# A change to a kernel

A Trainium2 kernel in raw Bass. Each change is traced through the code before it is run; then its result is given, and at the end why.

## The inputs

From the reference program:

~~~python
kernel_name = 'mk_gps_d2_gnn_r16_e8c618'
~~~

The reference program's inputs, by name, type and shape:

~~~text
x: float32 [3125, 256]
src: int32 [100000]
dst: int32 [100000]
edge_type_64: int32 [100000]
edge_weight: float32 [100000]
edge_weight_n2: float32 [100000]
L0_gnn_query_emb: float32 [256]
L0_gnn_Wq: float32 [256, 256]
L0_gnn_bq: float32 [256]
L0_gnn_Wk: float32 [256, 256]
L0_gnn_bk: float32 [256]
L0_gnn_Wv: float32 [256, 256]
L0_gnn_bv: float32 [256]
L0_gnn_rel_w: float32 [64, 64]
L0_gnn_Wo: float32 [256, 256]
L0_gnn_bo: float32 [256]
L0_gnn_gamma: float32 [256]
L0_gnn_beta: float32 [256]
L0_mix_Wq: float32 [4, 256, 256]
L0_mix_Wk: float32 [4, 256, 256]
L0_mix_Wv: float32 [4, 256, 256]
L0_mix_Wo: float32 [4, 256, 256]
L0_mix_bo: float32 [4, 256]
L0_mix_ln1_g: float32 [4, 256]
L0_mix_ln1_b: float32 [4, 256]
L0_mix_W1: float32 [4, 256, 1024]
L0_mix_b1: float32 [4, 1024]
L0_mix_W2: float32 [4, 1024, 256]
L0_mix_b2: float32 [4, 256]
L0_mix_ln2_g: float32 [4, 256]
L0_mix_ln2_b: float32 [4, 256]
L0_ffn_gate_w: float32 [256, 16]
L0_ffn_gate_b: float32 [16]
L0_ffn_w1: float32 [16, 256, 512]
L0_ffn_w2: float32 [16, 256, 512]
L0_ffn_w3: float32 [16, 512, 256]
L1_gnn_gamma: float32 [256]
L1_gnn_beta: float32 [256]
L1_gnn_W_in: float32 [256, 256]
L1_gnn_b_in: float32 [256]
L1_gnn_W_out: float32 [256, 256]
L1_gnn_b_out: float32 [256]
L1_gnn_W_x2i: float32 [512, 512]
L1_gnn_b_x2i: float32 [512]
L1_gnn_W_h2h: float32 [256, 512]
L1_mix_Wqkv: float32 [1536, 256]
L1_mix_Wout: float32 [256, 512]
L1_mix_bout: float32 [256]
L1_ffn_attention_mask: float32 [8, 1, 1, 256]
L1_ffn_wr: float32 [256, 1]
L1_ffn_br: float32 [1]
L1_ffn_w1: float32 [256, 1024]
L1_ffn_b1: float32 [1024]
L1_ffn_w2: float32 [1024, 256]
L1_ffn_b2: float32 [256]
~~~

## The kernel

This version passes the check below. Parts that the changes do not touch are left out, as marked.

~~~python
import struct
import concourse.bass as bass
from concourse import mybir
from contextlib import ExitStack
F32 = mybir.dt.float32
BF16 = mybir.dt.bfloat16
I32 = mybir.dt.int32
ALU = mybir.AluOpType
ACT = mybir.ActivationFunctionType
AX = mybir.AxisListType
ds = bass.ds
N = 3125
D = 256
P = 128
NT = -(-N // P)
TAIL = N - (NT - 1) * P
NU = 4
E = 100000
EP = 125
EC = E // EP
LAYERS = 4
# ... lines 22 to 28 stand in the diff
NP = NT * P
CELLS = NP * NP
# ... lines 31 to 33 left out
HEADS, HD, NREL = 4, 64, 64
NX, HX, TOP = 16, 512, 2
# ... lines 36 to 38 left out
def need(eng, sem, value):
    if not isinstance(value, int) or value > 0:
        eng.wait_ge(sem, value)
def steps(eng, count, unroll, lag, step, peel=1):
    for u in range(peel * unroll):
        step(u // unroll, u % unroll)
    with eng.Fori(peel, count // unroll) as i:
        for u in range(unroll):
            step(i, u)
    for u in range(count % unroll + lag):
        step(count // unroll, u)
def tile(i, u, k, unroll, count):
    t, r = i * unroll + (u - k), (u - k) % unroll
    return not isinstance(t, int) or 0 <= t < count, t, r
def uses(i, u, k, unroll, ring):
    v = u - k
    return (i + v // unroll) * (unroll // ring) + (v % unroll) // ring
def at(t):
    return ds(t, 1)
class LinAtt:
# ... lines 59 to 63 left out
        sb = lambda name, shape, dt=F32: k.sb(c, "l_" + name, shape, dt)
# ... lines 65 to 100 left out
    def on_dve(self, dve, T, q, u):
# ... lines 102 to 116 left out
        if (q, u) == (3, 0):
            dve.wait_ge(self.s_sq, T + 1)
            dve.tensor_reduce(va[:, :], self.SQ[:, :, :].rearrange("p j (h d) -> p (j h) d", h=LH), AX.X, ALU.add).then_inc(self.s_va, 1)
# ... lines 120 to 132 left out
    def on_act(self, act, T, q):
# ... lines 134 to 139 left out
        if q == 3:
            act.wait_ge(self.s_va, T + 1)
            act.activation(self.va[:, :], self.va[:, :], ACT.Sqrt, scale=1.0 / self.LD, bias=self.k.eps[:, :]).then_inc(self.s_sd, 1)
# ... lines 143 to 160 left out
    def finish_dve(self, dve):
        chunks = lambda x: x.rearrange("p (c n) -> p c n", c=2)
        dve.wait_ge(self.s_bd, 1)
        dve.tensor_tensor(self.CD[:, :, :], self.DOT[:, :].rearrange("p (c n) -> p c n", c=self.LC),
                          self.bd[:, :].unsqueeze(1).to_broadcast([P, self.LC, P]), ALU.mult).then_inc(self.s_cd, 1)
# ... lines 166 to 184 left out
        for ch in range(2):
# ... lines 186 to 188 left out
class Kernel:
# ... lines 190 to 193 left out
    def sb(self, ctx, name, shape, dt=F32):
        return ctx.enter_context(self.nc.sbuf_tensor(name, shape, dt))
# ... lines 196 to 265 left out
    def norm_x(self):
        nc, a, XN, RES = self.nc, self.a, self.XN, self.RES
        z_tail, s_in, s_st, s_sd, s_xn = (self.sem(f"x_{x}") for x in ("z", "in", "st", "sd", "xn"))
        with ExitStack() as c:
            X = self.sb(c, "x_X", [P, NT, D])
            st = self.sb(c, "x_stats", [P, NT, 6])
            mean, rstd = self.sb(c, "x_mean", [P, NT]), self.sb(c, "x_rstd", [P, NT])
            with nc.Block() as block:
                @block.sync
                def _(sp):
                    sp.wait_ge(z_tail, 1)
                    sp.dma_start(X[:, 0:NT - 1, :], a["x"][0:(NT - 1) * P, :].rearrange("(t p) d -> p t d", p=P)).then_inc(s_in, 16)
                    sp.dma_start(X[0:TAIL, NT - 1, :], a["x"][(NT - 1) * P:N, :]).then_inc(s_in, 16)
                @block.vector
                def _(dve):
                    dve.memset(X[:, NT - 1, :], 0.0).then_inc(z_tail, 1)
# ... lines 282 to 293 left out
                def _(act):
                    act.wait_ge(s_st, 1)
                    act.activation(rstd[:, :], rstd[:, :], ACT.Sqrt, bias=self.eps[:, :]).then_inc(s_sd, 1)
# ... lines 297 to 302 left out
    def sort_edges(self):
# ... lines 304 to 311 left out
        HC = 50
# ... lines 313 to 317 left out
        with ExitStack() as c:
# ... lines 319 to 321 left out
            CF, CROW = self.CELL, sb("crow", [P, 2, 4 * P])
# ... lines 323 to 340 left out
            with nc.Block() as block:
                @block.sync
                def _(sp):
                    for dst, x in ((DI, "dst"), (SI, "src"), (TI, "edge_type_64")):
                        sp.dma_start(dst[0:EP, 0:EC], a[x].rearrange("(p e) -> p e", p=EP)).then_inc(s_in, 16)
# ... lines 346 to 574 left out
    def place_pairs(self, pool, count):
        for _ in range(count):
            if self.placed < EC:
                i = self.placed
                need(pool, self.s_sc, 16 * i)
                pool.indirect_dma_start(self.pairs, bass.IndirectOffsetOnAxis(self.FARC[:, i:i + 1].bitcast(I32), 0),
                                        self.REC[:, i, 0:4].bitcast(F32), None, compute_op=ALU.add).then_inc(self.s_sc, 16)
                self.placed += 1
    def project(self):
# ... lines 584 to 589 left out
        with ExitStack() as c:
            W = self.sb(c, "p_W", [P, 2, 3 * D])
            bias = self.sb(c, "p_bias", [P, 3, D])
# ... lines 593 to 607 left out
                    def step(i, u):
                        on, t, r = tile(i, u, 1, NU, NT)
                        if on:
                            sp.wait_ge(s_kv, t + 1)
                            sp.dma_start(self.kv_tab[ds(t * P, P), :].rearrange("p (j d) -> p j d", j=2), kv[:, r % 2, :, :]).then_inc(s_out[r % 2], 16)
# ... lines 613 to 646 left out
                    def step(i, u):
                        on, t, r = tile(i, u, 0, NU, NT)
                        if on:
                            b = r % 2
                            act.wait_ge(s_tr, t + 1)
                            need(act, s_mm, t - 1)
                            act.activation(rowT[:, b, 0, :], pt[b][:, 0, :], ACT.Identity, bias=q01[:, 0:1])
                            act.activation(rowT[:, b, 1, :], pt[b][:, 1, :], ACT.Identity, bias=q01[:, 1:2]).then_inc(s_tt, 1)
# ... lines 655 to 679 left out
    def att_rows(self, keep):
# ... lines 681 to 689 left out
        with ExitStack() as c:
# ... lines 691 to 704 left out
            sums = [x[:, 0:HEADS * (HD + 1)] for x in pa]
# ... lines 706 to 711 left out
                    def step(i, u):
                        on, t, r = tile(i, u, 0, UB, RB)
                        if on and r % HB2 == 0:
                            h = r // HB2
                            need(sp, s_q, t - HB2)
                            sp.dma_start(dlb[:, h, :, :], self.dl_tab[ds(t * P, HB2 * P)].partition_broadcast(P)).then_inc(s_bc[h], 16)
                            sp.dma_start(tyb[:, h, :, :], self.ty_tab[ds(t * (ROW * P), HB2 * ROW * P)].partition_broadcast(NREL)).then_inc(s_bc[h], 16)
                        on, t, r = tile(i, u, 6, UB, RB)
                        if on:
                            sp.wait_ge(s_ev, t + 1)
                            sp.dma_start(self.row_tab[ds(t * P, P), :], arow[:, r, :]).then_inc(s_out[r], 16)
# ... lines 723 to 852 left out
    def att_nodes(self):
# ... lines 854 to 861 left out
        NR = SW // ROW
        with ExitStack() as c:
            sb = lambda name, shape, dt=F32: self.sb(c, "n_" + name, shape, dt)
            AR, oh = sb("AR", [P, 2, UB, HW]), sb("oh", [P, UB, P])
            MT, SCN = sb("MT", [P, HEADS, NR]), sb("SCN", [P, 2, HEADS, NR])
# ... lines 867 to 869 left out
            W = sb("W", [P, RB, HEADS])
# ... lines 871 to 875 left out
            with nc.Block() as block:
                @block.sync
                def _(sp):
                    def step(i, u):
                        on, t, r = tile(i, u, 0, 2 * UB, RB)
                        if on and r % UB == 0:
                            need(sp, s_pv, t - UB)
                            sp.dma_start(AR[:, r // UB, :, :], self.row_tab[ds(t * P, UB * P), :].rearrange("(t p) d -> p t d", p=P)).then_inc(s_ld[r // UB], 16)
                    steps(sp, RB, 2 * UB, 0, step)
                @block.gpsimd
                def _(pool):
                    self.place_pairs(pool, 15)
                    pool.wait_ge(s_w, 1)
                    def step(i, u):
                        on, t, r = tile(i, u, 0, 2 * UB, RB)
                        if on:
                            if r % UB == 0:
                                pool.wait_ge(s_ld[r // UB], i * 16 + 16)
                            x = AR[:, r // UB, r % UB, :].rearrange("p (h d) -> p h d", h=HEADS)
                            pool.tensor_tensor(x, x, W[:, at(t), :].squeeze(1).unsqueeze(2).to_broadcast([P, HEADS, HD + 1]), ALU.mult).then_inc(s_sc, 1)
# ... lines 896 to 898 left out
                def _(dve):
# ... lines 900 to 941 left out
                    dve.tensor_tensor(MT[:, :, :], SCN[:, 0, :, :], SCN[:, 1, :, :], ALU.max).then_inc(s_top, 1)
# ... lines 943 to 950 left out
                    def step(i, u):
# ... lines 952 to 954 left out
                        if on:
                            need(dve, s_pv, t - (UB - 1))
                            dve.tensor_scalar(oh[:, r % UB, :], self.iota_t[:, 0:P], self.DLC[:, at(t)], None, ALU.is_equal).then_inc(s_oh, 1)
# ... lines 958 to 996 left out
                    def step(i, u):
                        on, t, r = tile(i, u, 1, 2 * UB, RB)
                        if on:
                            pe.wait_ge(s_oh, t + 1)
                            pe.wait_ge(s_sc, t + 1)
                            need(pe, s_acc, t - 1)
                            pe.matmul(pv[r % 2], oh[:, r % UB, :], AR[:, r // UB, r % UB, :], start=True, stop=True).then_inc(s_pv, 1)
                    steps(pe, RB, 2 * UB, 1, step)
    def att_out(self):
# ... lines 1006 to 1011 left out
        with ExitStack() as c:
            sb = lambda name, shape, dt=F32: self.sb(c, "o_" + name, shape, dt)
            pb = lambda name, shape, dt=F32: self.pb(c, "o_" + name, shape, dt)
            X, VS = sb("X", [P, NT, D]), sb("VS", [P, NT, D])
# ... lines 1016 to 1022 left out
            with nc.Block() as block:
                @block.sync
                def _(sp):
                    sp.dma_start(W[:, :, :], a["L0_gnn_Wo"].rearrange("(c p) f -> p c f", p=P)).then_inc(s_in, 16)
                    for j, x in enumerate(("bo", "gamma", "beta")):
                        sp.dma_start(vec[:, j, :], a[f"L0_gnn_{x}"].partition_broadcast(P)).then_inc(s_in, 16)
                    sp.dma_start(VS[:, :, :], self.kv_tab[:, D:].rearrange("(t p) d -> p t d", p=P)).then_inc(s_in, 16)
                    sp.wait_ge(s_x, 1)
                    sp.dma_start(X[:, 0:NT - 1, :], a["x"][0:(NT - 1) * P, :].rearrange("(t p) d -> p t d", p=P)).then_inc(s_x, 16)
                    sp.dma_start(X[0:TAIL, NT - 1, :], a["x"][(NT - 1) * P:N, :]).then_inc(s_x, 16)
                @block.gpsimd
                def _(pool):
# ... lines 1035 to 1039 left out
                    with pool.Fori(0, NT) as t:
                        pool.tensor_tensor(RES[:, at(t), :], RES[:, at(t), :], X[:, at(t), :], ALU.add).then_inc(s_xr, 1)
                    self.place_pairs(pool, 22)
                @block.vector
                def _(dve):
                    dve.memset(X[:, NT - 1, :], 0.0).then_inc(s_x, 1)
# ... lines 1046 to 1084 left out
                def _(act):
                    def step(i, u):
                        on, t, r = tile(i, u, 0, NU, NT)
                        if on:
                            b = r % 2
                            act.wait_ge(s_tr, t + 1)
                            need(act, s_mm, t - 1)
                            act.activation(rowT[:, b, :, :], pt[b][:, :, :], ACT.Copy).then_inc(s_tt, 1)
                    steps(act, NT, NU, 0, step)
                    act.wait_ge(s_st, 1)
                    act.activation(rstd[:, :], rstd[:, :], ACT.Sqrt, bias=self.eps[:, :]).then_inc(s_sd, 1)
# ... lines 1096 to 1115 left out
    def mix0(self):
        nc, a, H = self.nc, self.a, self.RES
        MH, MD, FF, FC, GT = 8, 32, 1024, 8, 5
        SCALE = MD ** -0.25
        NG, GH = NT // GT, GT * P // 2
        n = self.sem
        names = ("w", "wf", "st", "sd", "row", "tr", "tt", "mm", "qk", "v", "cm", "cmt", "dg", "cmb", "kd", "ek", "cx", "cn", "ct", "ctt", "m", "ms",
                 "qd", "qe", "qr", "qtr", "qt", "y", "h", "st2", "sd2", "frow", "ftr", "ftt", "u", "gel", "fy", "fh",
                 "c0", "c1", "dE", "dP", "dV")
        S = {x: n("m_" + x) for x in names}
        s = lambda x: S[x]
        with ExitStack() as c:
# ... lines 1128 to 1130 left out
            g1, b1, g2, b2, bf = (sb(x, [P, k]) for x, k in (("g1", 2), ("b1", 2), ("g2", 2), ("b2", 2), ("bf", FC)))
# ... lines 1132 to 1134 left out
            QK = sb("QK", [P, NT, 2 * D])
# ... lines 1136 to 1142 left out
            flat = VX[:, :, :, :].rearrange("p t c n -> p (t c n)")
            W1 = flat[:, 0:2 * FF].rearrange("p (c f) -> p c f", c=2)
# ... lines 1145 to 1160 stand in the diff
                @block.gpsimd
                def _(pool):
# ... lines 1163 to 1171 left out
                        dve.bn_stats(st[:, at(t), :], H[:, at(t), :])
            for layer in range(LAYERS):
# ... lines 1174 to 1180 stand in the diff
                            self.place_pairs(pool, 1)
                    @block.sync
                    def _(sp):
                        w = lambda x: a["L0_mix_" + x]
                        for j, x in enumerate(("Wq", "Wk", "Wv")):
                            sp.dma_start(Wqkv[:, :, j * D:(j + 1) * D], w(x)[at(layer), :, :].squeeze(0).rearrange("(c p) f -> p c f", p=P)).then_inc(s("w"), 16)
                        for dst, x in ((g1, "ln1_g"), (b1, "ln1_b"), (g2, "ln2_g"), (b2, "ln2_b"), (bf, "b1")):
                            sp.dma_start(dst[:, :], w(x)[at(layer), :].squeeze(0).rearrange("(c p) -> p c", p=P)).then_inc(s("w"), 16)
# ... lines 1189 to 1201 stand in the diff
                        self.finish_stats(dve, st, mean[:, :], rstd[:, :], NT).then_inc(s("st"), 1)
                        dve.memset(CM[:, :], -BIG)
# ... lines 1204 to 1208 left out
                        def step(i, u):
                            on, t, r = tile(i, u, 0, NU, NT)
                            if on:
# ... lines 1212 to 1217 stand in the diff
                                dve.tensor_copy(VX[:, at(t), :, 0:P], pv[r % 2].rearrange("p (c n) -> p c n", c=2)).then_inc(s("v"), 1)
                                rows = slice(0, TAIL if isinstance(t, int) and t == NT - 1 else P)
# ... lines 1220 to 1225 stand in the diff
                        dve.drain()
# ... lines 1227 to 1230 left out
                        dve.tensor_copy(CMB[:, :], banks[2][:, 0:D])
                        dve.drain()
                        def step(i, u):
                            on, t, r = tile(i, u, 0, NU, NT)
                            if on:
                                need(dve, s("ek"), t - 1)
                                dve.tensor_tensor(KD[:, r % 2, :], QK[:, at(t), D:], CMB[:, :], ALU.subtract).then_inc(s("kd"), 1)
                                dve.tensor_tensor(H[:, at(t), :], H[:, at(t), :], brow[:, 0, :], ALU.add)
# ... lines 1239 to 1249 left out
                        dve.tensor_copy(M[:, :, :], banks[2][:, :].rearrange("p (c n) -> p c n", c=2)).then_inc(s("ms"), 1)
                        def step(i, u):
                            on, t, r = tile(i, u, 1, NU, NT)
                            if on:
                                b = r % 2
                                dve.wait_ge(s("qe"), t + 1)
                                dve.tensor_reduce(qs[:, b, :], mh(QE[:, b, :]), AX.X, ALU.add)
                            on0, t0, r0 = tile(i, u, 0, NU, NT)
                            if on0:
                                b0 = r0 % 2
                                need(dve, s("qe"), t0 - 1)
                                dve.tensor_reduce(qm[:, b0, :], mh(QK[:, at(t0), 0:D].squeeze(1)), AX.X, ALU.max)
# ... lines 1262 to 1264 left out
                            if on0:
                                dve.tensor_tensor(mh(QD[:, b0, :]), mh(QK[:, at(t0), 0:D].squeeze(1)), qm[:, b0, :].unsqueeze(2).to_broadcast([P, MH, MD]), ALU.subtract).then_inc(s("qd"), 1)
                            dve.drain()
                            if on:
                                dve.tensor_tensor(mh(QE[:, b, :]), mh(QE[:, b, :]), qs[:, b, :].unsqueeze(2).to_broadcast([P, MH, MD]), ALU.mult).then_inc(s("qr"), 1)
# ... lines 1270 to 1277 left out
                        self.finish_stats(dve, st, mean[:, :], rstd[:, :], NT).then_inc(s("st2"), 1)
# ... lines 1279 to 1295 stand in the diff
                                if on:
                                    for j in range(GT):
                                        t = g * GT + j
                                        if k == 0:
                                            need(dve, s("ftr"), t - 1 if j else t)
                                            dve.tensor_scalar(row[:, j % 2, :], H[:, at(t), :], mean[:, at(t)], rstd[:, at(t)],
                                                              ALU.subtract, ALU.mult).then_inc(s("frow"), 1)
# ... lines 1303 to 1318 stand in the diff
                        act.activation(rstd[:, :], rstd[:, :], ACT.Sqrt, bias=self.eps[:, :]).then_inc(s("sd"), 1)
                        act.wait_ge(s("w"), WALL)
                        def step(i, u):
                            on, t, r = tile(i, u, 0, NU, NT)
                            if on:
# ... lines 1324 to 1326 left out
                                for ch in range(2):
                                    last = act.activation(rowT[:, b, ch, :], pt[b][:, ch, :], ACT.Identity, scale=g1[:, ch:ch + 1], bias=b1[:, ch:ch + 1])
                                last.then_inc(s("tt"), 1)
                            on, t, r = tile(i, u, 1, NU, NT)
                            if on:
                                act.wait_ge(s("mm"), t + 1)
                                act.activation(QK[:, at(t), :], pqk[r % 2][:, :], ACT.Copy).then_inc(s("qk"), 1)
                        steps(act, NT, NU, 1, step)
                        def step(i, u):
                            on, t, r = tile(i, u, 0, NU, NT)
                            if on:
                                act.wait_ge(s("kd"), t + 1)
                                need(act, s("cx"), t - 1)
                                act.activation(EK[:, r % 2, :], KD[:, r % 2, :], ACT.Exp, scale=SCALE).then_inc(s("ek"), 1)
                        steps(act, NT, NU, 0, step)
                        def step(i, u):
                            on, t, r = tile(i, u, 0, NU, NT)
                            if on:
                                act.wait_ge(s("qd"), t + 1)
                                need(act, s("qtr"), t - 1)
                                act.activation(QE[:, r % 2, :], QD[:, r % 2, :], ACT.Exp, scale=SCALE).then_inc(s("qe"), 1)
                            on, t, r = tile(i, u, 2, NU, NT)
                            if on:
                                act.wait_ge(s("qtr"), t + 1)
                                need(act, s("y"), t - 1)
                                act.activation(rowT[:, r % 2, :, :], pt[r % 2], ACT.Copy).then_inc(s("qt"), 1)
                        steps(act, NT, NU, 2, step)
                        act.wait_ge(s("st2"), 1)
                        act.activation(rstd[:, :], rstd[:, :], ACT.Sqrt, bias=self.eps[:, :]).then_inc(s("sd2"), 1)
                        def step(i, u):
                            on, g, _ = tile(i, u, 0, 1, NG)
                            if on:
                                need(act, s("u"), g * (2 * FC))
                                for j in range(GT):
                                    t = g * GT + j
                                    act.wait_ge(s("ftr"), t + 1)
                                    for ch in range(2):
                                        last = act.activation(hT[:, ch, j * P:(j + 1) * P], pt[j % 2][:, ch, :], ACT.Identity, scale=g2[:, ch:ch + 1], bias=b2[:, ch:ch + 1])
                                    last.then_inc(s("ftt"), 1)
                                need(act, s("fy"), g * GT)
# ... lines 1367 to 1375 stand in the diff
                        def step(i, u):
                            on, t, r = tile(i, u, 0, NU, NT)
# ... lines 1378 to 1384 left out
                            if on:
# ... lines 1386 to 1389 left out
                                for ch in range(2):
                                    pe.matmul(pqk[b][:, :], rowT[:, b, ch, :], Wqkv[:, ch, 0:2 * D], start=ch == 0, stop=ch == 1)
# ... lines 1392 to 1400 stand in the diff
                        pe.matmul(banks[2][:, 0:D], self.ones[:, :], dg[:, :, :], start=True, stop=True).then_inc(s("cmb"), 1)
                        def step(i, u):
                            on, t, r = tile(i, u, 0, NU, NT)
                            if on:
                                pe.wait_ge(s("ek"), t + 1)
                                first, final = isinstance(t, int) and t == 0, isinstance(t, int) and t == NT - 1
                                rows = slice(0, TAIL if final else P)
                                for ch in range(2):
                                    last = pe.matmul(pcx[ch], EK[rows, r % 2, ch * P:(ch + 1) * P], VX[rows, at(t), ch, :], start=first, stop=final)
                                last.then_inc(s("cx"), 1)
# ... lines 1411 to 1416 left out
                        for ch in range(2):
                            last = pe.matmul(banks[2][:, ch * D:(ch + 1) * D], CT[:, ch, :], Wo[:, ch, :], start=True, stop=True)
# ... lines 1419 to 1440 left out
                        def step(i, u):
                            on, g, _ = tile(i, u, 0, 1, NG)
# ... lines 1443 to 1449 left out
                            on, g1_, _ = tile(i, u, 1, 1, NG)
                            if on:
                                pe.wait_ge(s("gel"), (g1_ + 1) * (2 * FC))
                                for j in range(GT):
                                    t = g1_ * GT + j
                                    need(pe, s("fh"), t - 1 if j else t)
# ... lines 1456 to 1478 stand in the diff
                        for x in names:
                            pool.sem_clear(S[x])
    def norm_rows(self, which):
        nc, XN, RES = self.nc, self.XN, self.RES
        s_st, s_sd = self.sem(which + "_st"), self.sem(which + "_sd")
        with ExitStack() as c:
            st = self.sb(c, which + "_stats", [P, NT, 6])
            mean, rstd = self.sb(c, which + "_mean", [P, NT]), self.sb(c, which + "_rstd", [P, NT])
            with nc.Block() as block:
# ... lines 1488 to 1499 left out
                def _(act):
                    act.wait_ge(s_st, 1)
                    act.activation(rstd[:, :], rstd[:, :], ACT.Sqrt, bias=self.eps[:, :]).then_inc(s_sd, 1)
    def route(self, ctx, xs_tab):
        nc, a, XN = self.nc, self.a, self.XN
        n = self.sem
        self.SLOT = SLOT = self.sb(ctx, "SLOT", [P, NT, 2], I32)
        self.GATE = GATE = self.sb(ctx, "GATE", [P, NT, 2])
        self.XTILE = XTILE = self.sb(ctx, "XTILE", [1, XT], I32)
# ... lines 1509 to 1511 left out
        with ExitStack() as c:
# ... lines 1513 to 1520 left out
            te, ti, tb = sb("te", [P, NX]), sb("ti", [P, NX], I32), sb("tb", [P, NX])
# ... lines 1522 to 1529 left out
            with nc.Block() as block:
                @block.sync
                def _(sp):
                    sp.dma_start(gw[:, :, :], a["L0_ffn_gate_w"].rearrange("(c p) f -> p c f", p=P)).then_inc(s_in, 16)
                    sp.dma_start(gb[:, :], a["L0_ffn_gate_b"].partition_broadcast(P)).then_inc(s_in, 16)
# ... lines 1535 to 1538 left out
                def _(dve):
# ... lines 1540 to 1542 left out
                    def step(i, u):
                        on, t, r = tile(i, u, 0, NU, NT)
                        if on:
                            need(dve, s_tr, t - 1)
                            dve.tensor_copy(row[:, r % 2, :], XN[:, at(t), :]).then_inc(s_row, 1)
                        on, t, r = tile(i, u, 2, NU, NT)
                        if on:
                            dve.wait_ge(s_mm, t + 1)
                            dve.tensor_tensor(LG[:, at(t), :], pl[r % 2][:, :], gb[:, :], ALU.add).then_inc(s_lg, 1)
# ... lines 1552 to 1603 left out
                    dve.tensor_tensor(TMP[:, :, :], TMP[:, :, :], tb[:, :].unsqueeze(1).to_broadcast([P, NT, NX]), ALU.add)
                    dve.drain()
                    for j, oh in enumerate((OH1, OH2)):
                        dve.tensor_tensor(FIRST[:, :, :], TMP[:, :, :], oh[:, :, :], ALU.mult)
                        dve.drain()
                        dve.tensor_reduce(sf[:, :], FIRST[:, :, :], AX.X, ALU.add)
# ... lines 1610 to 1615 left out
                    def step(i, u):
                        on, t, r = tile(i, u, 0, NU, NT)
                        if on:
                            act.wait_ge(s_tr, t + 1)
                            need(act, s_mm, t - 1)
                            act.activation(rowT[:, r % 2, :, :], pt[r % 2][:, :, :], ACT.Copy).then_inc(s_tt, 1)
# ... lines 1622 to 1625 left out
                def _(pe):
# ... lines 1627 to 1644 left out
                    pe.wait_ge(s_oh, 1)
                    pe.matmul(ppf[:, :, :], self.lower[:, :], OH[:, :, :], start=True, stop=True)
                    pe.matmul(ptot[:, :, :], self.ones[:, :], OH[:, :, :], start=True, stop=True).then_inc(s_pf, 1)
                @block.gpsimd
                def _(pool):
                    pool.wait_ge(s_slot, 1)
                    pool.wait_ge(s_z, 1 + 16 * (XT // 8))
                    def step(i, u):
                        on, t, r = tile(i, u, 0, NU, NT)
                        if on:
                            rows = TAIL if isinstance(t, int) and t == NT - 1 else P
                            need(pool, s_sc[r], i * 32)
                            pool.tensor_copy(srow[:, r, :], XN[:, at(t), :]).then_inc(s_cp, 1)
                            pool.tensor_copy(sidx[:, r, :], SLOT[:, at(t), :].squeeze(1)).then_inc(s_cp, 1)
                            pool.wait_ge(s_cp, t * 2 + 2)
                            for j in range(2):
                                pool.sem_inc(s_turn, 1)
                                pool.indirect_dma_start(xs_tab, bass.IndirectOffsetOnAxis(sidx[0:rows, r, j:j + 1], 0), srow[0:rows, r, :], None).then_inc(s_sc[r], 16)
                    steps(pool, NT, NU, 0, step)
                    for r in range(NU):
                        pool.wait_ge(s_sc[r], 32 * ((NT + NU - 1 - r) // NU))
    def experts(self, xs_tab, ys_tab):
        nc, a, XTILE = self.nc, self.a, self.XTILE
        n = self.sem
        HC = HX // P
# ... lines 1670 to 1672 left out
        XU = 4
        with ExitStack() as c:
# ... lines 1675 to 1677 left out
            W1, W2, W3 = sb("W1", [P, XU, 2, HX]), sb("W2", [P, XU, 2, HX]), sb("W3", [P, XU, HC, D])
# ... lines 1679 to 1683 left out
            with nc.Block() as block:
                @block.sync
                def _(sp):
                    regs = [sp.alloc_register(f"e_x{j}") for j in range(XU)]
                    ex = [None]
                    def step(i, u):
                        if u % XU == 0 and (not isinstance(i, int) or i < XT // XU):
                            sp.load(regs, XTILE[0:1, ds(i * XU, XU)])
                            ex[0] = [sp.snap(g, min_val=0, max_val=NX - 1) for g in regs]
                        on, t, r = tile(i, u, 0, XU, XT)
                        if on:
                            e = ex[0][r]
                            need(sp, s_tr, t - 3)
                            sp.dma_start(XS[:, r, :], xs_tab[ds(t * P, P), :]).then_inc(s_x[r], 16)
                            need(sp, s_h, t - 3)
                            sp.dma_start(W1[:, r, :, :], a["L0_ffn_w1"][at(e), :, :].squeeze(0).rearrange("(c p) f -> p c f", p=P)).then_inc(s_w[r], 16)
                            sp.dma_start(W2[:, r, :, :], a["L0_ffn_w2"][at(e), :, :].squeeze(0).rearrange("(c p) f -> p c f", p=P)).then_inc(s_w[r], 16)
                            need(sp, s_y, t - 3)
                            sp.dma_start(W3[:, r, :, :], a["L0_ffn_w3"][at(e), :, :].squeeze(0).rearrange("(c p) f -> p c f", p=P)).then_inc(s_w3[r], 16)
                    steps(sp, XT, XU, 0, step)
                @block.gpsimd
                def _(pool):
                    self.place_pairs(pool, 100)
# ... lines 1707 to 1723 left out
                def _(act):
                    def step(i, u):
# ... lines 1726 to 1741 left out
                        if on:
                            act.wait_ge(s_ys, t + 1)
                            act.dma_start(ys_tab[ds(t * P, P), :], ys[:, r % 2, :]).then_inc(s_out[r % 2], 16)
# ... lines 1745 to 1783 left out
    def combine(self, ys_tab):
# ... lines 1785 to 1788 left out
        with ExitStack() as c:
            Y, idx = self.sb(c, "c_Y", [P, 4, 2, D]), self.sb(c, "c_idx", [P, 4, 2], I32)
            with nc.Block() as block:
                @block.gpsimd
                def _(pool):
                    def step(i, u):
                        on, t, r = tile(i, u, 0, NU, NT)
                        if on:
                            need(pool, s_used, t - 3)
                            need(pool, s_got[r], i * 32)
                            pool.tensor_copy(idx[:, r, :], SLOT[:, at(t), :].squeeze(1)).then_inc(s_cp, 1)
                            pool.wait_ge(s_cp, t + 1)
                            for j in range(2):
                                pool.sem_inc(s_turn, 1)
                                pool.indirect_dma_start(Y[:, r, j, :], None, ys_tab, bass.IndirectOffsetOnAxis(idx[:, r, j:j + 1], 0)).then_inc(s_got[r], 16)
# ... lines 1804 to 1806 left out
                    def step(i, u):
                        on, t, r = tile(i, u, 0, NU, NT)
                        if on:
                            dve.wait_ge(s_got[r], i * 32 + 32)
                            for j in range(2):
                                last = dve.scalar_tensor_tensor(out=RES[:, at(t), :], in0=Y[:, r, j, :], scalar=GATE[:, at(t), j], in1=RES[:, at(t), :], op0=ALU.mult, op1=ALU.add)
                                if j:
                                    last.then_inc(s_used, 1)
                                dve.drain()
                    steps(dve, NT, NU, 0, step)
    def batch_norm(self, HB, FIO):
# ... lines 1818 to 1822 left out
        with ExitStack() as c:
            sb = lambda name, shape, dt=F32: self.sb(c, "b_" + name, shape, dt)
            pb = lambda name, shape, dt=F32: self.pb(c, "b_" + name, shape, dt)
            W, vec, bias = sb("W", [P, 2, 2 * D]), sb("vec", [P, 2, D]), sb("bias", [P, 2, D])
# ... lines 1827 to 1831 left out
            with nc.Block() as block:
                @block.sync
                def _(sp):
                    for j, x in enumerate(("in", "out")):
                        sp.dma_start(W[:, :, j * D:(j + 1) * D], a[f"L1_gnn_W_{x}"].rearrange("(c p) f -> p c f", p=P)).then_inc(s_in, 16)
                        sp.dma_start(bias[:, j, :], a[f"L1_gnn_b_{x}"].partition_broadcast(P)).then_inc(s_in, 16)
                    for j, x in enumerate(("gamma", "beta")):
                        sp.dma_start(vec[:, j, :], a[f"L1_gnn_{x}"].partition_broadcast(P)).then_inc(s_in, 16)
# ... lines 1840 to 1846 left out
                def _(dve):
# ... lines 1848 to 1851 left out
                    def step(i, u):
                        on, t, r = tile(i, u, 0, NU, NT)
                        if on:
                            need(dve, s_sq, t - 1)
                            dve.tensor_tensor(HB[:, at(t), :], XN[:, at(t), :], mean[:, :], ALU.subtract)
                            dve.drain()
                            dve.tensor_tensor(sq[:, r % 2, :], HB[:, at(t), :], HB[:, at(t), :], ALU.mult).then_inc(s_mean, 1)
# ... lines 1859 to 1864 left out
                    def step(i, u):
# ... lines 1866 to 1874 left out
                        if on:
                            b = r % 2
                            dve.wait_ge(s_mm, t + 1)
                            dve.tensor_tensor(FIO[:, at(t), :, :].squeeze(1), pf[b][:, :].rearrange("p (j d) -> p j d", j=2), bias[:, :, :], ALU.add).then_inc(s_f, 1)
# ... lines 1879 to 1881 left out
                def _(act):
                    act.wait_ge(s_var, 1)
                    act.activation(var[:, :], pvar[:, :], ACT.Sqrt, scale=1.0 / N, bias=self.eps[:, :]).then_inc(s_sd, 1)
                    def step(i, u):
                        on, t, r = tile(i, u, 0, NU, NT)
                        if on:
                            act.wait_ge(s_tr, t + 1)
                            need(act, s_mm, t - 1)
                            act.activation(rowT[:, r % 2, :, :], pt[r % 2][:, :, :], ACT.Copy).then_inc(s_tt, 1)
# ... lines 1891 to 1900 left out
                    def step(i, u):
                        on, t, r = tile(i, u, 0, NU, NT)
                        if on:
                            first, final = isinstance(t, int) and t == 0, isinstance(t, int) and t == NT - 1
                            rows = slice(0, TAIL if final else P)
                            pe.wait_ge(s_mean, t + 1)
                            last = pe.matmul(pvar[:, :], self.ones[rows, :], sq[rows, r % 2, :], start=first, stop=final)
                            last.then_inc(s_sq, 1)
                            if final:
                                pe.wait_ge(s_sq, NT)
                                pe.sem_inc(s_var, 1)
# ... lines 1912 to 1930 left out
    def pair_sums(self, HB, FIO, AIN):
# ... lines 1932 to 1935 left out
        NG = -(-NT // 2)
        with ExitStack() as c:
# ... lines 1938 to 1948 left out
            with nc.Block() as block:
                @block.sync
                def _(sp):
                    L.load(sp)
                    sp.dma_start(self.hb_tab.rearrange("(t p) d -> p t d", p=P), HB[:, :, :]).then_inc(s_park, 16)
                    for t in range(NT):
                        if t == 1:
                            sp.wait_ge(s_park, 16)
                        if t > 1:
                            sp.wait_ge(s_in, NG * (t - 1))
                            sp.wait_ge(s_tr, NG * (t - 1))
                        sp.dma_start(strips[t % 2], self.pairs[t * P * NP:(t + 1) * P * NP, :].rearrange("(p d) c -> p (d c)", p=P)).then_inc(s_x[t % 2], 16)
                    sp.wait_ge(s_in, NG * (NT - 1))
                    sp.wait_ge(s_tr, NG * (NT - 1))
# ... lines 1963 to 1967 left out
                def _(dve):
# ... lines 1969 to 1971 left out
                    def strip(t, j, b):
                        for v in range(32):
                            if v % 2 and v < NT or v == NT - 1:
                                g = v // 2
                                k = 2 if v % 2 else 1
                                dve.wait_ge(s_in, t * NG + (g + 1))
# ... lines 1978 to 1999 left out
                def _(pe):
                    L.ready(pe)
                    def strip(t, j, b):
                        X = strips[b].rearrange("p (d c) -> p d c", c=2)
# ... lines 2004 to 2124 left out
    def last_ffn(self, w_tab, out):
        nc, a, XN, RES = self.nc, self.a, self.XN, self.RES
        FF, FC, GT = 1024, 8, 5
        NG, GH = NT // GT, GT * P // 2
# ... lines 2129 to 2132 left out
        with ExitStack() as c:
            sb = lambda name, shape, dt=F32: self.sb(c, "f_" + name, shape, dt)
            pb = lambda name, shape, dt=F32: self.pb(c, "f_" + name, shape, dt)
            W1, W2, bf, brow = sb("W1", [P, 2, FF]), sb("W2", [P, FC, D]), sb("bf", [P, FC]), sb("brow", [1, D])
            row, hT, G1 = sb("rows", [P, 2, D]), sb("hT", [P, 2, GT * P]), sb("G1", [P, FC, GT * P])
# ... lines 2138 to 2141 left out
            G, GA, GK, gm, g1 = sb("G", [P, NT]), sb("GA", [P, NT]), sb("GK", [P, NT]), sb("gm", [P, 1]), sb("g1", [1, 1])
            gs, cand, pre, cum, left = sb("gs", [P, 1]), sb("cand", [P, NT]), sb("pre", [P, NT]), sb("cum", [P, NT]), sb("left", [P, 1])
            pt = [pb(f"pt{b}", [P, 2, P]) for b in range(2)]
            pu = [pb(f"pu{b}", [P, GH]) for b in range(4)]
# ... lines 2146 to 2290 left out
        self.pairs, self.cell_tab = self.dram("pairs", [CELLS + E, 2]), self.dram("cell_tab", [EC, EP])
# ... lines 2292 to 2297 left out
        self.REC, self.FARC = self.sb(table, "REC", [EP, EC, 8], BF16), self.sb(table, "FARC", [EP, EC])
# ... lines 2299 to 2304 left out
                self.CELL, self.FARF, self.C2 = self.sb(cells, "CELL", [EP, EC]), self.sb(cells, "FARF", [EP, EC]), self.sb(cells, "C2", [EP, 1])
# ... lines 2306 to 2350 left out
~~~

## The check

Each version is built for the chip and then run in the instruction-level simulator with its race detector on. The run must end, and the outputs must be finite and agree with the reference within bounds. A version can fail by a data race, a semaphore race, a deadlock, NaN or inf, wrong values, a read of memory that it has not written, or a refusal by the build. The simulator fills memory that was never written with NaN and refuses most reads of bytes that still belong to an earlier tile.

## Change 1, to the kernel above

~~~diff
--- before.py
+++ after.py
@@ -22,7 +22,7 @@
 SW = 1024
 ROW = 4
 UB = 4
-BESIDE = (40, 90, 90, 90)
+BESIDE = 95
 RB = 240
 SR = RB // 2
 MT = 8
@@ -1145,16 +1145,13 @@
             W2 = flat[:, 2 * FF:2 * FF + FC * D].rearrange("p (c f) -> p c f", c=FC)
             G = QK[:, 0:10, :].rearrange("p t c -> p (t c)").rearrange("p (f n) -> p f n", f=FC)
             hT = QK[:, 10:15, :].rearrange("p t c -> p (t c)")[:, 0:2 * GT * P].rearrange("p (c n) -> p c n", c=2)
-            crow = QK[0:EP, 15:19, :].rearrange("p t c -> p (t c)")[:, 0:2 * MT * EP].rearrange("p (b e n) -> p b e n", b=2, e=MT)
-            same = QK[0:EP, 19:21, :].rearrange("p t c -> p (t c)").bitcast(BF16)[:, 0:2 * MT * EP].rearrange("p (b e n) -> p b e n", b=2, e=MT)
-            place = sb("place", [EP, MT])
+            crow, same, place = sb("crow", [EP, 2, MT, EP]), sb("same", [EP, 2, MT, EP], BF16), sb("place", [EP, MT])
             banks = [pb(f"bank{b}", [P, 512]) for b in range(8)]
             pt = [banks[b][:, 0:D].rearrange("p (c n) -> p c n", c=2) for b in range(2)]
             pqk, pv = [banks[2], banks[3]], [banks[4][:, 0:D], banks[5][:, 0:D]]
             pcx = [banks[6][:, 0:P + 1], banks[7][:, 0:P + 1]]
-            pu = [banks[b] for b in (2, 3, 6)]
-            met = banks[7][0:EP, 0:8 * MT].rearrange("p (e j) -> p e j", j=8)
-            edges = lambda t: slice((layer * NT + t) * MT, (layer * NT + t + 1) * MT)
+            met = [banks[b][0:EP, 0:8 * MT].rearrange("p (e j) -> p e j", j=8) for b in (6, 7)]
+            edges = lambda layer, t: ds((layer * NT + t) * MT, MT)
             py = [banks[4][:, 0:D], banks[5][:, 0:D]]
             mh = lambda x: x.rearrange("p (h d) -> p h d", h=MH)
             with nc.Block() as block:
@@ -1174,7 +1171,7 @@
                 with nc.Block() as block:
                     @block.gpsimd
                     def _(pool):
-                        for _ in range(BESIDE[layer]):
+                        for _ in range(BESIDE):
                             t = self.placed // MT - layer * NT
                             if t >= 0 and self.placed % MT == 0:
                                 pool.wait_ge(s("dV"), t + 1)
@@ -1189,13 +1186,15 @@
                         sp.dma_start(brow[:, 0, :], w("bo")[at(layer), :].squeeze(0).partition_broadcast(P)).then_inc(s("w"), 16)
                         sp.dma_start(brow[:, 1, :], w("b2")[at(layer), :].squeeze(0).partition_broadcast(P)).then_inc(s("w"), 16)
                         sp.dma_start(Wo[:, :, :], w("Wo")[at(layer), :, :].squeeze(0).rearrange("(c p) f -> p c f", p=P)).then_inc(s("w"), 16)
+                        def step(i, u):
+                            on, t, r = tile(i, u, 0, NU, NT)
+                            if on:
+                                need(sp, s("dE"), t - 1)
+                                sp.dma_start(crow[:, r % 2, :, :], self.cell_tab[edges(layer, t), :].partition_broadcast(EP)).then_inc(s(f"c{r % 2}"), 16)
+                        steps(sp, NT, NU, 0, step)
                         sp.wait_ge(s("cx"), NT)
                         sp.dma_start(W1, w("W1")[at(layer), :, :].squeeze(0).rearrange("(c p) f -> p c f", p=P)).then_inc(s("wf"), 16)
                         sp.dma_start(W2, w("W2")[at(layer), :, :].squeeze(0).rearrange("(c p) f -> p c f", p=P)).then_inc(s("wf"), 16)
-                        sp.wait_ge(s("h"), NT)
-                        for t in range(NT):
-                            need(sp, s("dE"), t - 1)
-                            sp.dma_start(crow[:, t % 2, :, :], self.cell_tab[edges(t), :].partition_broadcast(EP)).then_inc(s(f"c{t % 2}"), 16)
                     WALL = 16 * 11
                     @block.vector
                     def _(dve):
@@ -1212,6 +1211,9 @@
                                 need(dve, s("tr"), t - 1)
                                 dve.tensor_scalar(row[:, r % 2, :], H[:, at(t), :], mean[:, at(t)], rstd[:, at(t)],
                                                   ALU.subtract, ALU.mult).then_inc(s("row"), 1)
+                                dve.wait_ge(s(f"c{r % 2}"), 16 * uses(i, u, 0, NU, 2) + 16)
+                                need(dve, s("dP"), t - 1)
+                                dve.tensor_tensor(same[:, r % 2, :, :], crow[:, r % 2, :, :], self.CELL[:, edges(layer, t)].unsqueeze(2).to_broadcast([EP, MT, EP]), ALU.is_equal).then_inc(s("dE"), 1)
                             on, t, r = tile(i, u, 2, NU, NT)
                             if on:
                                 dve.wait_ge(s("mm"), t + 1)
@@ -1220,6 +1222,12 @@
                                 need(dve, s("cm"), t)
                                 dve.wait_ge(s("qk"), t + 1)
                                 dve.tensor_tensor(CM[rows, :], CM[rows, :], QK[rows, at(t), D:], ALU.max).then_inc(s("cm"), 1)
+                                found, sums = met[r % 2], self.REC[:, edges(layer, t), 0:4].bitcast(F32)
+                                dve.wait_ge(s("dP"), t + 1)
+                                dve.tensor_reduce(sums, found[:, :, 0:6].rearrange("p e (w j) -> p e w j", j=3), AX.X, ALU.add)
+                                dve.scalar_tensor_tensor(out=place[:, :], in0=found[:, :, 6], scalar=self.C2[:, :], in1=self.FARC[:, edges(layer, t)], op0=ALU.is_lt, op1=ALU.mult)
+                                dve.drain()
+                                dve.tensor_tensor(self.FARC[:, edges(layer, t)].bitcast(I32), place[:, :], self.FARF[:, edges(layer, t)], ALU.add).then_inc(s("dV"), 1)
                         steps(dve, NT, NU, 2, step)
                         dve.wait_ge(s("cmt"), 1)
                         dve.tensor_reduce(cmT[:, :], pt[0], AX.X, ALU.max)
@@ -1279,17 +1287,6 @@
                         dve.wait_ge(s("sd2"), 1)
                         dve.reciprocal(rstd[:, :], rstd[:, :])
                         dve.drain()
-                        def same_pairs(t):
-                            dve.wait_ge(s(f"c{t % 2}"), 16 * (t // 2 + 1))
-                            need(dve, s("dP"), t - 1)
-                            dve.tensor_tensor(same[:, t % 2, :, :], crow[:, t % 2, :, :], self.CELL[:, edges(t)].unsqueeze(2).to_broadcast([EP, MT, EP]), ALU.is_equal).then_inc(s("dE"), 1)
-                        def merge(t):
-                            dve.wait_ge(s("dP"), t + 1)
-                            sums = self.REC[:, edges(t), 0:4].bitcast(F32)
-                            dve.tensor_reduce(sums, met[:, :, 0:6].rearrange("p e (w j) -> p e w j", j=3), AX.X, ALU.add)
-                            dve.scalar_tensor_tensor(out=place[:, :], in0=met[:, :, 6], scalar=self.C2[:, :], in1=self.FARC[:, edges(t)], op0=ALU.is_lt, op1=ALU.mult)
-                            dve.drain()
-                            dve.tensor_tensor(self.FARC[:, edges(t)].bitcast(I32), place[:, :], self.FARF[:, edges(t)], ALU.add).then_inc(s("dV"), 1)
                         def step(i, u):
                             for k in (0, 1):
                                 on, g, _ = tile(i, u, k, 1, NG)
@@ -1303,16 +1300,11 @@
                                             dve.drain()
                                             dve.tensor_tensor(H[:, at(t), :], H[:, at(t), :], brow[:, 1, :], ALU.add)
                                         else:
-                                            if t:
-                                                merge(t - 1)
-                                            same_pairs(t)
                                             dve.wait_ge(s("fy"), t + 1)
                                             dve.tensor_tensor(H[:, at(t), :], H[:, at(t), :], py[j % 2], ALU.add).then_inc(s("fh"), 1)
                                             dve.drain()
                                             dve.bn_stats(st[:, at(t), :], H[:, at(t), :])
-                        for g in range(NG + 1):
-                            step(g, 0)
-                        merge(NT - 1)
+                        steps(dve, NG, 1, 1, step)
                     @block.scalar
                     def _(act):
                         act.wait_ge(s("st"), 1)
@@ -1367,9 +1359,8 @@
                                 for f in range(FC):
                                     for h in range(2):
                                         act.wait_ge(s("u"), g * (2 * FC) + (2 * f + h + 1))
-                                        act.activation(G[:, f, h * GH:(h + 1) * GH], pu[(2 * f + h) % 3][:, 0:GH], ACT.Gelu, bias=bf[:, f:f + 1]).then_inc(s("gel"), 1)
-                        for g in range(NG):
-                            step(g, 0)
+                                        act.activation(G[:, f, h * GH:(h + 1) * GH], banks[(2, 3, 6, 7)[2 * (f % 2) + h]][:, 0:GH], ACT.Gelu, bias=bf[:, f:f + 1]).then_inc(s("gel"), 1)
+                        steps(act, NG, 1, 0, step)
                     @block.tensor
                     def _(pe):
                         pe.wait_ge(s("w"), WALL)
@@ -1392,9 +1383,15 @@
                                 for ch in range(2):
                                     last = pe.matmul(pv[b], rowT[:, b, ch, :], Wqkv[:, ch, 2 * D:], start=ch == 0, stop=ch == 1)
                                 last.then_inc(s("mm"), 1)
+                                pe.wait_ge(s("dE"), t + 1)
+                                need(pe, s("dV"), t - 1)
+                                for e in range(MT):
+                                    last = pe.matmul(met[b][:, e, 0:7], same[:, b, e, :], self.REC[:, ds((layer * NT + t) * MT + e, 1), 0:7].squeeze(1), start=True, stop=True)
+                                last.then_inc(s("dP"), 1)
                         steps(pe, NT, NU, 1, step)
                         pe.wait_ge(s("cm"), NT)
                         pe.wait_ge(s("qk"), NT)
+                        pe.wait_ge(s("dV"), NT)
                         pe.transpose(pt[0][:, 0, :], CM[:, 0:P], self.identf[:, :])
                         pe.transpose(pt[0][:, 1, :], CM[:, P:], self.identf[:, :]).then_inc(s("cmt"), 1)
                         pe.wait_ge(s("dg"), 1)
@@ -1456,23 +1453,17 @@
                                     for f in range(FC):
                                         last = pe.matmul(py[j % 2], G[:, f, j * P:(j + 1) * P], W2[:, f, :], start=f == 0, stop=f == FC - 1)
                                     last.then_inc(s("fy"), 1)
-                                    pe.wait_ge(s("dE"), t + 1)
-                                    need(pe, s("dV"), t)
-                                    for e in range(MT):
-                                        last = pe.matmul(met[:, e, 0:7], same[:, t % 2, e, :], self.REC[:, (layer * NT + t) * MT + e, 0:7], start=True, stop=True)
-                                    last.then_inc(s("dP"), 1)
                             on, g, _ = tile(i, u, 0, 1, NG)
                             if on:
                                 pe.wait_ge(s("ftt"), (g + 1) * GT)
                                 for f in range(FC):
                                     for h in range(2):
-                                        need(pe, s("gel"), g * (2 * FC) + (2 * f + h - 2))
+                                        need(pe, s("gel"), g * (2 * FC) + (2 * f + h - 3))
                                         for ch in range(2):
-                                            last = pe.matmul(pu[(2 * f + h) % 3][:, 0:GH], W1[:, ch, f * P:(f + 1) * P], hT[:, ch, h * GH:(h + 1) * GH],
+                                            last = pe.matmul(banks[(2, 3, 6, 7)[2 * (f % 2) + h]][:, 0:GH], W1[:, ch, f * P:(f + 1) * P], hT[:, ch, h * GH:(h + 1) * GH],
                                                              start=ch == 0, stop=ch == 1)
                                         last.then_inc(s("u"), 1)
-                        for g in range(NG + 1):
-                            step(g, 0)
+                        steps(pe, NG, 1, 1, step)
                 with nc.Block() as block:
                     @block.gpsimd
                     def _(pool):
~~~

### Trace

1. The hunks in diff order.
- `BESIDE` becomes the scalar 95.
- `crow`, `same`, `place` become own SBUF tensors, where the first two were views into `QK`. `met` becomes two views in banks 6 and 7, and `pu` goes. `edges` takes `layer` and returns a `ds`.
- The pool loop runs `range(BESIDE)`.
- The SP `crow` loads move ahead of the `cx` wait, in a `steps` loop.
- The DVE compare moves to the k=0 part of the first row loop, and the merge to its k=2 part.
- The FFN copies of both are removed, and the DVE loop there becomes `steps(dve, NG, 1, 1, step)`.
- ACT and PE FFN use banks (2, 3, 6, 7), with the `gel` wait at -3.
- PE places the pair matmuls after the QKV matmuls and adds `pe.wait_ge(s("dV"), NT)`.

2. Placing counts. Each layer merges 25 tiles of 8, which is 200 columns, and 4 layers make 800 = `EC`. Layer 0 places 0..94 and waits `dV` at each multiple of 8; at 88 it waits for 12. Layer 1 places 95..189: t = 11 - 25 is negative, so there is no wait, but those columns were merged in layer 0, before the block ended. Layers 2 and 3 place 190..284 and 285..379, below the 400 and 600 merged by earlier layers. No unmerged column is placed, and later `place_pairs` calls are capped by `if self.placed < EC`.

3. Space. `crow` is 2*8*125*4 = 8000 bytes and `same` 4000 bytes per partition. Among the visible neighbours are `QK` at 51200, `H` at 25600 and `REC` at 12800. The full total cannot be formed, since several allocations are left out. Growth is under 12 KiB and nothing printed puts the sum near the limit.

4. Loop shapes. `steps(sp, NT, NU, 0)` peels t = 0..3, loops i = 1..5 for 4..23, and the tail gives step(6,0), t = 24. DVE with lag 2 ends at step(6,2), whose k=2 part is t = 24. PE with lag 1 ends at step(6,1), k=1, t = 24. All tiles are covered, and r%2 equals t%2 because NU is even.

5. Can `crow` be overwritten early, or its semaphore be met by another increment? SP has `need(sp, s("dE"), t - 1)`: for t = 2 it waits `dE` ≥ 1, which is the compare of tile 0. DVE waits `16 * uses(i, u, 0, NU, 2) + 16`: t = 0 gives 16, t = 6 (i=1, u=2) gives 16*3+16 = 64, the fourth even tile, and t = 24 gives 16*12+16 = 208, the thirteenth. The next load on c0 is issued only after the compare that waited for the prior full count, so one DMA per semaphore is in flight. The warning in the Trainium skill's page "DMA: Bandwidth & Descriptors" about two in-flight DMAs sharing one semaphore does not bite.

6. `same`: DVE writes slot t%2 after `need(dve, s("dP"), t - 1)`, so tile t-2's eight matmuls are done. PE reads after `pe.wait_ge(s("dE"), t + 1)`. The `dP` increment sits on the last matmul, and the TensorE page states that matmuls complete in program order. Closed.

7. `met`: PE at tile t has `need(pe, s("dV"), t - 1)`, so for t = 2 merge 0 is complete before bank 6 is rewritten. The merge reads after `dP` ≥ t+1. DVE may read bank 6 while PE writes bank 7, which are different banks. The eight matmuls start fresh on disjoint columns 8e..8e+6 and none accumulates, so clearing the bits loses no data. The reads use 0:6 and 6 of each group, all written.

8. Do banks 6 and 7 clash with `pcx`? `pcx` matmuls come after `pe.wait_ge(s("dV"), NT)`, so merge 24 has finished reading. `pqk` holds 2 and 3, `pv` 4 and 5, `pt` 0 and 1 in that loop. No overlap.

9. Deadlock among DVE, PE and ACT. DVE step T needs `tr` ≥ T-1 and `dP` ≥ T-1. The latter is tile T-2, done in PE step T-1, which needs `row` ≥ T (DVE step T-1), `dE` ≥ T-1 (DVE step T-2) and `dV` ≥ T-3 (merge T-4, DVE step T-2). The k=2 part needs `mm`, `qk` and `dP` at T-1, from the same PE step and from ACT. At T = 2, PE step 1 needs `row` 2, `dE` 1, nothing of `dV`. SP needs only `dE`. Every edge points to an earlier step, so there is no cycle.

10. Merge ordering on DVE. The reduce writes `REC`, the next instruction writes `place`, then `dve.drain()`, then `FARC` is written with the `dV` increment. So both results are complete when pool or PE sees `dV`. `place` is rewritten by the next merge after the read of it, with several DVE instructions between in queue order. That is write-after-read on one strict FIFO engine; the read-after-write warning on the VectorE page concerns the other direction, and the drain covers that. Closed.

11. Operand legality. `REC[:, edges(layer, t), 0:4].bitcast(F32)` now has a run-time offset with a dtype of another size. Offset 8*n in bf16 is 4*n in fp32, so it divides exactly and is aligned. The printed lines show no run-time offset combined with a size-changing bitcast, so how the builder handles it is not settled here. `scalar_tensor_tensor` has one PSUM input and a [P,1] scalar. `REC[...].squeeze(1)` gives [125, 7] moving against a bf16 [125, 125] stationary.

12. FFN loops. NG = 5, unroll 1: step(0,0), the loop over 1..4, then step(5,0) with only the lagged part, g = 4. Bank index 2*(f%2)+h is n%4 for n = 2f+h, and the reuse at n needs gelu n-4 done, count n-3, which is the wait given. 16 is a multiple of 4, so groups join cleanly: g = 1, n = 0 waits 13, which is gelu 12 of group 0, the last on bank 2. The `j % 2` buffers keep their `t - 1 if j else t` waits with symbolic t.

13. Bank 7's first FFN write comes after `ftt`, hence after `st2`, which follows the DVE chain that consumed the context sums. `W1` and `W2` loads still follow `cx` ≥ NT. All semaphores used (c0, c1, dE, dP, dV) are in `names` and cleared per layer in a separate block.

14. Weighing. No race, cycle or miscount follows from the printed lines. The riskiest new access is the PE write of `met` into banks 6 and 7 shared with `pcx`, closed by `pe.wait_ge(s("dV"), NT)` and `need(pe, s("dV"), t - 1)`. The remaining doubts are the run-time bitcast and the unseen space total. The forecast is a pass.

Verdict before the run: it passes the check (chance of passing: 77 in 100).

### Result

The version failed with a data race.

~~~text
RaceCondition: Single-core race (core 0)
WRITE(m_place) without proper synchronization with prior op READ(m_place) which is DVE instruction #545, but this WRITE is only synchronized with DVE instructions through #544.
Prior Instruction I-2625 : DVE TensorTensor out=[dt.int32@FARC_set:[[800, 125], [1, 8]]] in=[dt.float32@m_place_set:[[8, 125], [1, 8]], dt.float32@FARF_set:[[800, 125], [1, 8]]] op=AluOpType.add  update:S[m_dV]++1
Current Instruction I-2638 : DVE TensorScalarPtr out=[dt.float32@m_place_set:[[8, 125], [1, 8]]] in=[dt.float32@m_bank7_set+6:[[512, 125], [8, 8]], dt.float32@C2_set:[[1, 125], [1, 1]], dt.float32@FARC_set+8:[[800, 125], [1, 8]]] op0=AluOpType.is_lt reverse0=False op1=AluOpType.mult reverse1=False apply_transpose=False is_tensor_scalar_addr=False is_scalar_tensor_tensor=True is_tensor_tensor_scan=False negate_second_output=False 
~~~

## Trying a fix

The message names `m_place`: I-2625, the `tensor_tensor` that reads `place` and raises `m_dV`, is DVE #545. I-2638, the next `scalar_tensor_tensor`, writes `place` while DVE is synchronized only through #544. Its operands, bank 7 and `FARC` at +8, make it tile 1, so the reader is tile 0's merge. The `dve.drain()` inside a merge stands before that reader, so it covers #544 only. Moving the merge into the k=2 part of the row loop lost the drains that stood between merges in the feed-forward loop; queue order, on which step 10 relied, does not count. A repair must make the write of tile t wait for the reader of tile t-1, whose increment brings `dV` to t. `need(dve, s("dV"), t)` does so exactly, as `need(dve, s("cm"), t)` does for `CM`.

~~~diff
--- before.py
+++ after.py
@@ -1226,4 +1226,5 @@
                                 dve.wait_ge(s("dP"), t + 1)
                                 dve.tensor_reduce(sums, found[:, :, 0:6].rearrange("p e (w j) -> p e w j", j=3), AX.X, ALU.add)
+                                need(dve, s("dV"), t)
                                 dve.scalar_tensor_tensor(out=place[:, :], in0=found[:, :, 6], scalar=self.C2[:, :], in1=self.FARC[:, edges(layer, t)], op0=ALU.is_lt, op1=ALU.mult)
                                 dve.drain()
~~~

Before tile t writes `place`, `dV` must reach t, which the earlier merge on the same queue supplies, so the read is complete and no cycle arises. At t = 0 no wait is built; separate blocks and the clearing of `dV` part the layers. No storage or count changes. The remaining risk is a fault later in the run that the early stop hid, such as the dynamic `REC` and `FARC` slices or the new feed-forward loops. The recount finds none. Chance of passing: 83 in 100.

The patched version passed the check.

The pass confirms that `place` lacked order for the checker; no chip run was made. The patch cures the fault for the check and gives up only overlap of this write with the previous merge's end. "A repair must make the write of tile t wait for the reader of tile t-1" is too strong: two `place` slots would do, since slot reuse needs merge t-2. "covers #544 only": it covers everything through #544.

## Why change 1 failed

For the race detector, DVE queue order alone does not order a later write after an earlier read; the rule comes from the message. Before the change, `need(pe, s("dV"), t)` also ordered the merges through `dP`. With t - 1, `dP` ≥ t+1 proves only merge t-2 finished, while `place` stayed single.

A chip is not harmed by the code and pages (not run): the skill's PSUM page calls the VectorE queue strict FIFO, and several DVE instructions intervene.

On a chip. Only the checker objects to this; by the code and the pages no harm to the result on a chip follows (not run).

The trace in hindsight. Step 10 reached the pair and closed it wrongly: "write-after-read on one strict FIFO engine". It found no drain or semaphore after the read. Its "the drain covers that" is true of what it speaks of, the write and the later read of `place` inside one merge; it does not reach the next merge's write.

Step 7 already held the deciding number: `need(pe, s("dV"), t - 1)` proves merge t-2. Applied to `place` as well as `met`, it shows one slot guarded at distance two.

The merge's old place gave orderings that step 1 did not list, among them PE's `need(pe, s("dV"), t)`, which was removed, and the `dve.drain()` after the `H` add, which stays but no longer stands between merges. Step 14 named the `met` banks as the riskiest access, although those were properly guarded. Its "No race, cycle or miscount follows from the printed lines" was false for this check.

To carry over. When a pipelining change relaxes a cross-engine wait from the previous trip to the one before it, check every scratch tensor of that loop, including those used by one engine only: each needs as many slots as the wait's new distance, or an order of its own, such as a wait or a drain after the read. Queue order on DVE alone does not satisfy the race detector for a rewrite after a read.
